# A change to a kernel

A Trainium2 kernel in raw Bass. Each change is traced through the code before it is run; then its result is given, and at the end why.

## The inputs

The reference program's inputs, by name, type and shape:

~~~text
L0_attn_x: float32 [16, 256, 128]
L0_attn_Wq: float32 [128, 128]
L0_attn_bq: float32 [128]
L0_attn_Wk: float32 [128, 128]
L0_attn_bk: float32 [128]
L0_attn_Wv: float32 [128, 128]
L0_attn_bv: float32 [128]
L0_attn_Wo: float32 [128, 128]
L0_attn_bo: float32 [128]
L0_ffn_gate_w: float32 [32, 128]
L0_ffn_gate_bias: float32 [32]
L0_ffn_expert_gate: float32 [32, 64, 128]
L0_ffn_expert_up: float32 [32, 64, 128]
L0_ffn_expert_down: float32 [32, 128, 64]
L0_ffn_shared_gate: float32 [128, 128]
L0_ffn_shared_up: float32 [128, 128]
L0_ffn_shared_down: float32 [128, 128]
~~~

## The kernel

This version passes the check below. Parts that the changes do not touch are left out, as marked.

~~~python
import concourse.bass as bass
from concourse import mybir
from contextlib import ExitStack
TOKENS, DIM = 4096, 128
SEQ, HEADS, HEAD_DIM = 256, 16, 8
EXPERTS, INTER = 32, 64
EXPERT_GROUPS, TOP_K, TOP_GROUPS = 4, 8, 2
ROUTED_SCALING = 2.5
LN_EPS = 1e-5
GROUP = 512
GROUPS = TOKENS // GROUP
TILES = GROUP // 128
SEQS = GROUP // SEQ
CHUNK = 64
CHUNKS = SEQ // CHUNK
QUADS = HEADS // 4
BLOCKS = EXPERTS * INTER // 128 + 1
ROUTED = BLOCKS - 1
PIECES = 4
PIECE = ROUTED // PIECES
SLOTS = BLOCKS
HEAD_SLOTS = 5
LAG = 3
POOL_LOWS = (9, 10, 11)
VECTOR_LOWS = BLOCKS - len(POOL_LOWS)
CONST_COLS = {"ident": 128, "block": 128, "tri": 64, "ones": 16, "lower": 16, "head": 4}
def attention_moe_kernel(nc, xT_d, x_d, attn_w_d, attn_cols_d, bo_d, gate_bias_d,
                         up_d, down_d, const_d, out_d):
    F32, F32R = mybir.dt.float32, mybir.dt.float32r
    ALU = mybir.AluOpType
    ACT = mybir.ActivationFunctionType
    AX = mybir.AxisListType
    ctx = ExitStack()
    with ctx:
        def sb(name, shape, dt=F32):
            return ctx.enter_context(nc.sbuf_tensor(name, shape, dt))
        def sem(name):
            return ctx.enter_context(nc.semaphore(name))
        const = sb("const", [128, sum(CONST_COLS.values())])
        at, views = 0, {}
        for name, n in CONST_COLS.items():
            views[name] = const[:, at:at + n]
            at += n
        ident, block_mask, tri = views["ident"], views["block"], views["tri"]
        head_ones, lower, in_quad = views["ones"], views["lower"], views["head"]
        attn_w = sb("attn_w", [128, 4 * DIM + EXPERTS])
        wqT, wkT, wvT, woT = (attn_w[:, i * DIM:(i + 1) * DIM] for i in range(4))
        gate_wT = attn_w[:, 4 * DIM:4 * DIM + EXPERTS]
        attn_cols = sb("attn_cols", [128, 3])
        row_bias = sb("row_bias", [128, DIM])
        gate_bias = sb("gate_bias", [128, EXPERTS])
        bv_wide = sb("bv_wide", [128, 128])
        gate_hi = sb("gate_hi", [128, BLOCKS * 128], F32R)
        gate_lo = sb("gate_lo", [128, BLOCKS * 128], F32R)
        up_hi = sb("up_hi", [128, BLOCKS * 128], F32R)
        up_lo = sb("up_lo", [128, BLOCKS * 128], F32R)
        down_hi = sb("down_hi", [128, BLOCKS * 128], F32R)
        down_lo = sb("down_lo", [128, BLOCKS * 128], F32R)
        neg_half = sb("neg_half", [128, TILES])
        NC = SEQS * CHUNKS
        xT = sb("xT", [128, NC, 2, CHUNK])
        xT_once = xT[:, :, 0, :]
        qT, kT = sb("qT", [128, GROUP]), sb("kT", [128, GROUP])
        k_sum = sb("k_sum", [128, GROUP])
        q_heads = sb("q_heads", [128, 4, GROUP])
        v_pair = sb("v_pair", [128, SEQS * CHUNKS * QUADS, 4, 16])
        k_twice = sb("k_twice", [128, SEQS, CHUNKS - 1, 128])
        kv_blocks = sb("kv_blocks", [128, SEQS, CHUNKS - 1, 128])
        probs = sb("probs", [128, SEQS, QUADS, CHUNKS, 2, CHUNK])
        inv_den = sb("inv_den", [128, TILES * HEADS])
        inv_wide = sb("inv_wide", [128, TILES * HEADS, HEAD_DIM])
        inv_denT = sb("inv_denT", [128, GROUP])
        attnT = sb("attnT", [128, GROUP])
        x_tok = sb("x_tok", [128, TILES, DIM])
        resid = sb("resid", [128, TILES, DIM])
        stats = sb("stats", [128, TILES, 6])
        mean_var = sb("mean_var", [128, TILES, 2])
        var1, rstd1 = sb("var1", [128, TILES]), sb("rstd1", [128, TILES])
        x1 = [sb(f"x1_{u}", [128, TILES, DIM]) for u in range(2)]
        x1T = sb("x1T", [128, GROUP])
        x1_hi = [sb(f"x1_hi{u}", [128, GROUP], F32R) for u in range(2)]
        x1_lo = [sb(f"x1_lo{u}", [128, GROUP], F32R) for u in range(2)]
        NE = TILES * EXPERTS
        NG = TILES * EXPERT_GROUPS
# ... lines 85 to 104 left out
        var2, rstd2 = sb("var2", [128, TILES]), sb("rstd2", [128, TILES])
        out_sb = sb("out_sb", [128, TILES, DIM])
        gate_raw = weight_wide[:, :, :].rearrange("p b t -> p (b t)")[:, 0:BLOCKS * 128]
        up_raw = sb("up_raw", [128, BLOCKS * 128])[:, :]
        down_raw = sb("down_raw", [128, BLOCKS * 128])[:, :]
        weight_d = nc.dram_tensor("weight_d", (2, EXPERTS, GROUP), F32).ap()
        banks = [ctx.enter_context(nc.psum_tensor(f"bank{i}", [128, 512], F32)) for i in range(8)]
        up_banks = banks[0:3]
        y_bank = banks[3]
        mid_banks = banks[4:6]
        work_bank = banks[6]
        o_bank = banks[7]
        seq_banks = (o_bank, work_bank)
        apart, const_loaded, zeroed, w_attn_loaded = (sem(n) for n in ("apart", "const_loaded", "zeroed", "w_attn_loaded"))
        gate_loaded, up_loaded, down_loaded, gate_split, up_split, down_split, setup_chain = (
            sem(n) for n in ("gate_loaded", "up_loaded", "down_loaded", "gate_split", "up_split", "down_split", "setup_chain"))
        bias_mm, bias_done, xT_loaded, q_proj = (sem(n) for n in ("bias_mm", "bias_done", "xT_loaded", "q_proj"))
        q_exp, k_proj, k_exp, q_masked = (sem(n) for n in ("q_exp", "k_proj", "k_exp", "q_masked"))
        v_proj, v_copied, kT_turned = (sem(n) for n in ("v_proj", "v_copied", "kT_turned"))
        kT_copied, kv_ready, kv_copied, k_scanned = (sem(n) for n in ("kT_copied", "kv_ready", "kv_copied", "k_scanned"))
        qk_sum_done, scores_ready, probs_done, o_ready = (sem(n) for n in ("qk_sum_done", "scores_ready", "probs_done", "o_ready"))
        den_ready, inv_done, inv_widened, inv_turned = (sem(n) for n in ("den_ready", "inv_done", "inv_widened", "inv_turned"))
        inv_copied, attn_done, proj_ready, x_tok_loaded = (sem(n) for n in ("inv_copied", "attn_done", "proj_ready", "x_tok_loaded"))
        x_bias_done, resid_done, ln_chain, var1_done = (sem(n) for n in ("x_bias_done", "resid_done", "ln_chain", "var1_done"))
        rstd1_done, x1_done, x1_turned, x1T_copied = (sem(n) for n in ("rstd1_done", "x1_done", "x1_turned", "x1T_copied"))
        x1_hi_done, x1_lo_done, gate_ready, gate_exp = (sem(n) for n in ("x1_hi_done", "x1_lo_done", "gate_ready", "gate_exp"))
        route_chain, weight_done, weight_turned, weightT_copied = (sem(n) for n in ("route_chain", "weight_done", "weight_turned", "weightT_copied"))
        weight_written, g_ready, u_ready, silu_done = (sem(n) for n in ("weight_written", "g_ready", "u_ready", "silu_done"))
        gated_done, hidden_done, down_done, y_copied = (sem(n) for n in ("gated_done", "hidden_done", "down_done", "y_copied"))
        hidden_hi_done, hidden_lo_done, pool_lo_done = (sem(n) for n in ("hidden_hi_done", "hidden_lo_done", "pool_lo_done"))
        y_turned, resid2_done, ln2_chain, var2_done = (sem(n) for n in ("y_turned", "resid2_done", "ln2_chain", "var2_done"))
        rstd2_done, out_done, out_stored = (sem(n) for n in ("rstd2_done", "out_done", "out_stored"))
        wide_loaded = [sem(f"wide_loaded{p}") for p in range(PIECES)]
        def reached(count):
            return max(count, 0) if isinstance(count, int) else count
        def vector_lows(n):
            return n + 1 - sum(i <= n for i in POOL_LOWS)
        def schedule(slot, eng):
            def run(slots, g, u, **what):
                for n in slots:
                    slot(n, g, u, **what)
            every, head, rest = range(SLOTS), range(HEAD_SLOTS), range(HEAD_SLOTS, SLOTS)
            run(every, -2, 0, ffn=False, mid=False, front=True, tail=False)
            run(every, -1, 1, ffn=False, mid=True, front=True, tail=False)
            run(head, 0, 0, ffn=True, mid=True, front=True, tail=False)
            for g in range(GROUPS - 2):
                u = g % 2
                run(rest, g, u, ffn=True, mid=True, front=True, tail=False)
                run(head, g + 1, 1 - u, ffn=True, mid=True, front=True, tail=True)
            last = GROUPS - 1
            run(rest, last - 1, 0, ffn=True, mid=True, front=False, tail=False)
            run(head, last, 1, ffn=True, mid=False, front=False, tail=True)
            run(rest, last, 1, ffn=True, mid=False, front=False, tail=False)
            run(head, last + 1, 0, ffn=False, mid=False, front=False, tail=True)
        block = ctx.enter_context(nc.Block())
        @block.sync
        def _(sp):
            sp.dma_start(attn_w[:, :], attn_w_d).then_inc(w_attn_loaded, 16)
            sp.dma_start(attn_cols[:, :], attn_cols_d).then_inc(w_attn_loaded, 16)
            def address(value):
                return value if isinstance(value, int) else sp.snap(value)
            def slot(n, g, u, ffn, mid, front, tail):
                m, f = g + 1, g + 2
                if front and n == 5:
                    at = address(f * (2 * GROUP))
                    sp.wait_ge(v_proj, reached(SEQS * f))
                    sp.sem_inc(apart, 1)
                    sp.dma_start(xT[:, :, :, :].rearrange("p c j t -> p (c j t)"), xT_d[:, bass.ds(at, 2 * GROUP)]
                                 ).then_inc(xT_loaded, 16)
                if mid and n == 0:
                    at = address(m * GROUP)
                    sp.wait_ge(x_bias_done, reached(m))
                    sp.sem_inc(apart, 1)
                    sp.dma_start(x_tok[:, :, :], x_d[bass.ds(at, GROUP), :].rearrange("(a p) c -> p a c", p=128)
                                 ).then_inc(x_tok_loaded, 16)
                if isinstance(g, int) and g == -2 and n == 5:
                    sp.dma_start(const[:, :], const_d).then_inc(const_loaded, 16)
                    sp.dma_start(row_bias[:, :], bo_d.partition_broadcast(128)).then_inc(const_loaded, 16)
                    sp.dma_start(gate_bias[:, :], gate_bias_d.partition_broadcast(128)).then_inc(const_loaded, 16)
                    sp.dma_start(gate_raw, up_d[:, 0:BLOCKS * 128]).then_inc(gate_loaded, 16)
                    sp.dma_start(up_raw, up_d[:, BLOCKS * 128:2 * BLOCKS * 128]).then_inc(up_loaded, 16)
                    sp.dma_start(down_raw, down_d).then_inc(down_loaded, 16)
                if tail and n == 4:
                    t = g - 1
                    at = address(t * GROUP)
                    sp.wait_ge(out_done, reached(t + 1))
                    sp.sem_inc(apart, 1)
                    sp.dma_start(out_d[bass.ds(at, GROUP), :].rearrange("(a p) c -> p a c", p=128),
                                 out_sb[:, :, :]).then_inc(out_stored, 16)
                if ffn and n in (5, 9):
                    load_wide(2 + (n - 5) // 4, g, u)
                if mid and n == 14:
                    for p in range(PIECES):
                        sp.wait_ge(wide_loaded[p], reached(32 * m))
                        sp.sem_inc(apart, 1)
                    sp.wait_ge(weightT_copied, reached(m + 1))
                    sp.sem_inc(apart, 1)
                    sp.dma_start(weight_d[1 - u], weightT[:, :]).then_inc(weight_written, 16)
                if mid and n == 16:
                    for p in range(2):
                        load_wide(p, m, 1 - u)
# ... lines 206 to 221 left out
        def _(pe):
            def mm(out, lhsT, rhs, start=True, stop=True, **k):
                return nc.tensor.matmul(out, lhsT, rhs, start=start, stop=stop, **k)
            pe.wait_ge(w_attn_loaded, 32)
            pe.wait_ge(setup_chain, 1)
            mm(mid_banks[0][:, 0:DIM], bv_wide[:, :], woT).then_inc(bias_mm, 1)
            def up(n, g, u):
                if n == 0:
# ... lines 230 to 235 left out
                for k, hi, lo, ready in ((2 * n, gate_hi, gate_lo, g_ready), (2 * n + 1, up_hi, up_lo, u_ready)):
# ... lines 237 to 248 left out
                    mm(out, hi[:, cols], x1_lo[u][:, :], start=False, stop=False)
                    mm(out, lo[:, cols], x1_hi[u][:, :], start=False).then_inc(ready, 1)
            def down(n, g):
                if n in POOL_LOWS:
# ... lines 253 to 262 left out
                mm(y_bank[:, :], down_lo[:, cols], hidden_hi[h][:, :], start=False, stop=n == BLOCKS - 1
                   ).then_inc(down_done, 1)
            def scores(m, pair):
                b, q = divmod(2 * pair, QUADS)
                if pair == 0:
                    if isinstance(m, int) and m == 0:
                        pe.wait_ge(bias_done, 1)
                    pe.wait_ge(k_exp, reached(m + 1))
                    pe.wait_ge(q_masked, reached(m + 1))
                    pe.wait_ge(gate_exp, reached(m))
                    pe.wait_ge(weightT_copied, reached(m))
                else:
                    pe.wait_ge(probs_done, reached(SEQS * QUADS * m + 2 * pair))
                for c in range(CHUNKS):
                    t = slice(b * SEQ + c * CHUNK, b * SEQ + (c + 1) * CHUNK)
                    for half in range(2):
                        for i in range(2):
                            rows = slice(32 * (q + i), 32 * (q + i) + 32)
                            last = mm(mid_banks[i][64 * half:64 * half + 64, 128 * c:128 * c + 128],
                                      kT[rows, t], q_heads[rows, half:4:2, t])
                            if c == CHUNKS - 1 and half == 1:
                                last.then_inc(scores_ready, 1)
            def between_chunks(m, b):
                if b == 0:
                    pe.wait_ge(k_exp, reached(m + 1))
                    pe.wait_ge(q_exp, reached(m + 1))
                    pe.wait_ge(kv_copied, reached(SEQS * (m + 1)))
                for c in range(CHUNKS - 1):
                    t = slice(b * SEQ + (c + 1) * CHUNK, (b + 1) * SEQ)
                    mm(o_bank[:, t], kv_blocks[:, b, c, :], qT[:, t], start=c == 0, stop=False,
                       skip_group_check=True)
            def within_chunks(m, b):
                pe.wait_ge(probs_done, reached(SEQS * QUADS * m + QUADS * (b + 1)))
                for c in range(CHUNKS):
                    t = slice(b * SEQ + c * CHUNK, b * SEQ + (c + 1) * CHUNK)
                    for pair in range(2):
                        for q in range(QUADS):
                            v = v_pair[:, (b * CHUNKS + c) * QUADS + q, 2 * pair:2 * pair + 2, :]
                            last = mm(o_bank[32 * q:32 * q + 32, t], v, probs[:, b, q, c, pair, :],
                                      start=False, stop=pair == 1, skip_group_check=True)
                if b == SEQS - 1:
                    last.then_inc(o_ready, 1)
            def slot(n, g, u, ffn, mid, front, tail):
                m, f = g + 1, g + 2
                if tail and n == 0:
                    down(BLOCKS - LAG, g - 1)
                if ffn:
# ... lines 310 to 312 left out
                if mid and n == 10:
                    pe.wait_ge(x1T_copied, reached(m + 1))
                    pe.wait_ge(resid_done, reached(m + 1))
                    for i in range(TILES):
                        last = mm(mid_banks[0][:, EXPERTS * i:EXPERTS * (i + 1)],
                                  x1T[:, 128 * i:128 * i + 128], gate_wT)
                    last.then_inc(gate_ready, 1)
                if ffn and n >= LAG:
                    down(n - LAG, g)
                if tail and n == 3:
                    t = g - 1
                    pe.wait_ge(kv_copied, reached(SEQS * min(t + 3, GROUPS) if isinstance(t, int) else SEQS * (t + 3)))
                    pe.wait_ge(y_copied, reached(t + 1))
                    for i in range(TILES):
# ... lines 327 to 335 left out
                if mid and n == 2:
                    between_chunks(m, 1)
                    pe.wait_ge(qk_sum_done, reached(m + 1))
                    pe.wait_ge(probs_done, reached(SEQS * QUADS * m + 7))
                    for i in range(TILES):
                        last = mm(mid_banks[0][:, HEADS * i:HEADS * i + HEADS],
# ... lines 342 to 345 left out
                if mid and n == 4:
                    pe.wait_ge(inv_widened, reached(m + 1))
                    pe.wait_ge(probs_done, reached(SEQS * QUADS * (m + 1)))
                    for i in range(TILES):
                        wide = inv_wide[:, HEADS * i:HEADS * (i + 1), :].rearrange("p h d -> p (h d)")
                        last = nc.tensor.transpose(mid_banks[1][:, 128 * i:128 * i + 128], wide, ident)
                    last.then_inc(inv_turned, 1)
                if mid and n == 6:
                    pe.wait_ge(attn_done, reached(m + 1))
                    for i in range(TILES):
                        last = mm(mid_banks[0][:, 128 * i:128 * i + 128], attnT[:, 128 * i:128 * i + 128], woT)
                    last.then_inc(proj_ready, 1)
                if mid and n == 9:
                    pe.wait_ge(x1_done, reached(m + 1))
                    pe.wait_ge(inv_copied, reached(m + 1))
                    for i in range(TILES):
                        last = nc.tensor.transpose(mid_banks[1][:, 128 * i:128 * i + 128],
                                                   x1[1 - u][:, i, :], ident)
                    last.then_inc(x1_turned, 1)
                if front and n == 10:
                    pe.wait_ge(attn_done, reached(f))
                    pe.wait_ge(xT_loaded, reached(16 * (f + 1)))
                    mm(o_bank[:, :], wkT, xT_once).then_inc(k_proj, 1)
                    pe.wait_ge(resid2_done, reached(f - 1))
                    pe.wait_ge(kv_copied, reached(SEQS * f))
                    mm(work_bank[:, :], wqT, xT_once).then_inc(q_proj, 1)
                if front and n == 11:
                    for b in range(SEQS):
                        if b == 0:
                            pe.wait_ge(k_exp, reached(f + 1))
                        else:
                            pe.wait_ge(q_exp, reached(f + 1))
                        for c in range(CHUNKS):
                            x = xT[:, b * CHUNKS + c, :, :].rearrange("p j t -> p (j t)")
                            last = mm(seq_banks[b][:, 128 * c:128 * c + 128], x, wvT)
                        last.then_inc(v_proj, 1)
                if front and n == 13:
                    if isinstance(g, int) and g == -2:
                        pe.wait_ge(const_loaded, 48)
                    for b in range(SEQS):
                        pe.wait_ge(v_copied, reached(SEQS * f + b + 1))
                        pe.sem_inc(apart, 1)
                        for c in range(CHUNKS - 1):
                            k = kT[:, b * SEQ + c * CHUNK:b * SEQ + (c + 1) * CHUNK]
                            last = nc.tensor.transpose(seq_banks[b][0:CHUNK, 128 * c:128 * c + 128], k, ident)
                        last.then_inc(kT_turned, 1)
                if mid and n == 14:
                    pe.wait_ge(weight_done, reached(m + 1))
                    pe.wait_ge(x1_hi_done, reached(m + 1))
                    for i in range(TILES):
                        last = nc.tensor.transpose(mid_banks[1][0:EXPERTS, 128 * i:128 * i + 128],
                                                   weight[:, EXPERTS * i:EXPERTS * (i + 1)], ident)
                    last.then_inc(weight_turned, 1)
                if front and n == 15:
                    for b in range(SEQS):
                        pe.wait_ge(kT_copied, reached(SEQS * f + b + 1))
                        for c in range(CHUNKS - 1):
                            first = (b * CHUNKS + c) * QUADS
                            last = mm(seq_banks[b][:, 128 * c:128 * c + 128], k_twice[:, b, c, :],
                                      v_pair[:, first:first + QUADS, 0:4:3, :])
                        last.then_inc(kv_ready, 1)
                if front and n >= 15:
                    scores(f, n - 15)
            schedule(slot, pe)
        @block.scalar
        def _(act):
            act.wait_ge(w_attn_loaded, 32)
            def high_part(n, g):
                if n == 0:
                    act.wait_ge(gated_done, reached(BLOCKS * g + 1))
                else:
                    act.wait_ge(hidden_done, reached(ROUTED * g + n))
                act.wait_ge(down_done, reached(BLOCKS * g + (n - 2 if n >= 3 else {0: -1, 1: 0, 2: -2}[n])))
                nc.scalar.activation(hidden_hi[n % 3][:, :], units[n % 3][:, :], ACT.Copy
                                     ).then_inc(hidden_hi_done, 1)
            def slot(n, g, u, ffn, mid, front, tail):
                m, f = g + 1, g + 2
                if tail and n == 3:
                    t = g - 1
                    act.wait_ge(down_done, reached(BLOCKS * (t + 1)))
                    act.wait_ge(y_turned, reached(t))
                    nc.scalar.activation(yT[:, :], y_bank[:, :], ACT.Copy).then_inc(y_copied, 1)
                if ffn:
                    act.wait_ge(g_ready, reached(BLOCKS * g + n + 1))
# ... lines 430 to 437 left out
                if mid and n == 4:
                    act.wait_ge(inv_turned, reached(m + 1))
                    act.wait_ge(attn_done, reached(m))
                    nc.scalar.activation(inv_denT[:, :], mid_banks[1][:, :], ACT.Copy).then_inc(inv_copied, 1)
                if mid and n == 9:
                    act.wait_ge(x1_turned, reached(m + 1))
                    act.wait_ge(gate_ready, reached(m))
                    act.wait_ge(x1_lo_done, reached(m))
                    nc.scalar.activation(x1T[:, :], mid_banks[1][:, :], ACT.Copy).then_inc(x1T_copied, 1)
                    act.wait_ge(u_ready, reached(BLOCKS * (m - 1) + 1))
                    nc.scalar.activation(x1_hi[1 - u][:, :], mid_banks[1][:, :], ACT.Copy
# ... lines 449 to 454 left out
                if front and n == 10:
                    act.wait_ge(k_proj, reached(f + 1))
                    act.wait_ge(o_ready, reached(f))
                    act.wait_ge(kT_turned, reached(SEQS * f))
                    act.wait_ge(k_scanned, reached(SEQS * f))
                    nc.scalar.activation(kT[:, :], o_bank[:, :], ACT.Exp, bias=attn_cols[:, 1:2]).then_inc(k_exp, 1)
                    act.wait_ge(q_proj, reached(f + 1))
                    act.wait_ge(qk_sum_done, reached(f))
                    nc.scalar.activation(qT[:, :], work_bank[:, :], ACT.Exp, bias=attn_cols[:, 0:1]
                                         ).then_inc(q_exp, 1)
                if front and n in (11, 12):
                    b = n - 11
                    act.wait_ge(v_proj, reached(SEQS * f + b + 1))
                    if b == 0:
                        act.wait_ge(zeroed, 1)
                        act.wait_ge(kv_ready, reached(SEQS * f))
                    first = b * CHUNKS * QUADS
                    for half in range(2):
                        rows, dims = slice(64 * half, 64 * half + 64), slice(HEAD_DIM * half, HEAD_DIM * (half + 1))
                        last = nc.scalar.activation(
                            v_pair[rows, first:first + CHUNKS * QUADS, 0:4:3, dims],
                            seq_banks[b][rows, :].rearrange("p (a j d) -> p a j d", j=2, d=16)[:, :, :, dims], ACT.Copy)
                    last.then_inc(v_copied, 1)
                if front and n in (12, 13):
                    if n == 12:
                        act.wait_ge(q_exp, reached(f + 1))
                        act.wait_ge(const_loaded, 48)
                    for j in (2 * (n - 12), 2 * (n - 12) + 1):
                        last = nc.scalar.activation(q_heads[:, j, :], qT[:, :], ACT.Copy, scale=in_quad[:, j:j + 1])
                    if n == 13:
                        last.then_inc(q_masked, 1)
                if front and n == 13:
                    for b in range(SEQS):
                        act.wait_ge(kT_turned, reached(SEQS * f + b + 1))
                        for half in range(2):
                            last = nc.scalar.activation(
                                k_twice[64 * half:64 * half + 64, b, :, :].rearrange("p c t -> p (c t)"),
                                seq_banks[b][0:CHUNK, 0:128 * (CHUNKS - 1)], ACT.Copy)
                        last.then_inc(kT_copied, 1)
                if mid and n == 14:
                    act.wait_ge(weight_turned, reached(m + 1))
                    act.wait_ge(weight_written, reached(16 * m))
                    nc.scalar.activation(weightT[:, :], mid_banks[1][0:EXPERTS, :], ACT.Copy
                                         ).then_inc(weightT_copied, 1)
                if tail and n == 0:
                    high_part(BLOCKS - 1, g - 1)
                if ffn and n >= 1:
                    high_part(n - 1, g)
                if isinstance(g, int) and g == -2 and n == 14:
                    act.wait_ge(gate_loaded, 16)
                    nc.scalar.activation(gate_hi[:, :], gate_raw, ACT.Copy).then_inc(gate_split, 1)
                if isinstance(g, int) and g == -2 and n == 15:
                    act.wait_ge(up_loaded, 16)
                    nc.scalar.activation(up_hi[:, :], up_raw, ACT.Copy).then_inc(up_split, 1)
                if isinstance(g, int) and g == -1 and n == 2:
                    act.wait_ge(down_loaded, 16)
                    nc.scalar.activation(down_hi[:, :], down_raw, ACT.Copy).then_inc(down_split, 1)
            schedule(slot, act)
        @block.vector
        def _(dve):
            V = nc.vector
            dve.wait_ge(w_attn_loaded, 32)
            V.tensor_copy(bv_wide[:, :], attn_cols[:, 2:3].to_broadcast([128, 128])).then_inc(setup_chain, 1)
            V.memset(neg_half[:, :], -0.5).then_inc(setup_chain, 1)
            dve.sem_inc(resid2_done, 1)
# ... lines 520 to 523 left out
            def low_part(n, g):
                dve.wait_ge(hidden_hi_done, reached(BLOCKS * g + n + 1))
                V.tensor_tensor(hidden_lo[n % 3][:, :], units[n % 3][:, :],
                                hidden_hi[n % 3][:, :].bitcast(F32), ALU.subtract).then_inc(hidden_lo_done, 1)
            def masked_probs(m, pair):
                for i in (2 * pair, 2 * pair + 1):
                    b, q = divmod(i, QUADS)
                    dve.wait_ge(scores_ready, reached(SEQS * QUADS * m + i + 1))
                    if i == 0:
                        dve.wait_ge(o_ready, reached(m))
                    V.tensor_tensor(probs[:, b, q, :, :, :].rearrange("p c j s -> p (c j) s"),
                                    mid_banks[i % 2][:, :].rearrange("p (c s) -> p c s", s=CHUNK),
                                    tri.unsqueeze(1).to_broadcast([128, 2 * CHUNKS, CHUNK]), ALU.mult
                                    ).then_inc(probs_done, 1)
            NORM_LINKS = 2
            def norm_stats(rows, st, mv, var, chain, base, done):
                for i in range(TILES):
                    last = V.bn_stats(st[:, i, :], rows[:, i, :])
                last.then_inc(chain, 1)
                dve.wait_ge(chain, reached(base + 1))
                dve.sem_inc(apart, 1)
                for i in range(TILES):
                    last = V.bn_aggr(mv[:, i, :], st[:, i, :])
                last.then_inc(chain, 1)
                dve.wait_ge(chain, reached(base + NORM_LINKS))
                V.tensor_scalar(var[:, :], mv[:, :, 1], LN_EPS, None, ALU.add).then_inc(done, 1)
            def normalise(dst, rows, mv, rstd, done):
                for i in range(TILES):
                    last = V.tensor_scalar(dst[:, i, :], rows[:, i, :], mv[:, i, 0:1], rstd[:, i:i + 1],
                                           ALU.subtract, ALU.mult)
                last.then_inc(done, 1)
            ROUTE_LINKS = 15
            def by_tile(a):
                return a[:, :].rearrange("p (a e) -> p a e", a=TILES)
            def by_group(a):
                return a[:, :].rearrange("p (k e) -> p k e", k=NG)
            def linked(ins, m, number):
                ins.then_inc(route_chain, 1)
                dve.wait_ge(route_chain, reached(ROUTE_LINKS * m + number))
                dve.sem_inc(apart, 1)
            def expert_scores(m):
                dve.wait_ge(gate_exp, reached(m + 1))
                linked(V.tensor_scalar(exp_neg[:, :], exp_neg[:, :], 1.0, None, ALU.add), m, 1)
                linked(V.reciprocal(score[:, :], exp_neg[:, :]), m, 2)
                linked(V.tensor_tensor(by_tile(choice), by_tile(score),
                                       gate_bias[:, :].unsqueeze(1).to_broadcast([128, TILES, EXPERTS]), ALU.add), m, 3)
            def group_tops(m):
                for k in range(NG):
                    last = V.max(top_of_group[:, k, :], by_group(choice)[:, k, :])
                linked(last, m, 4)
# ... lines 574 to 608 left out
            def slot(n, g, u, ffn, mid, front, tail):
# ... lines 610 to 627 left out
                if mid and n == 3:
# ... lines 629 to 632 left out
                    V.tensor_copy(inv_wide[:, :, :], inv_den[:, :].unsqueeze(2).to_broadcast(
                        [128, TILES * HEADS, HEAD_DIM])).then_inc(inv_widened, 1)
                if tail and n == 4:
                    t = g - 1
                    dve.wait_ge(rstd2_done, reached(t + 1))
                    normalise(out_sb, out_sb, mean_var2, rstd2, out_done)
                if mid and n == 5:
                    dve.wait_ge(o_ready, reached(m + 1))
                    dve.wait_ge(inv_copied, reached(m + 1))
                    dve.wait_ge(proj_ready, reached(m))
                    V.tensor_tensor(attnT[:, :], o_bank[:, :], inv_denT[:, :], ALU.mult).then_inc(attn_done, 1)
                if mid and n == 6:
                    dve.wait_ge(proj_ready, reached(m + 1))
# ... lines 646 to 655 left out
                    normalise(x1[1 - u], resid, mean_var, rstd1, x1_done)
                if front and n == 11:
                    dve.wait_ge(k_exp, reached(f + 1))
                    dve.wait_ge(den_ready, reached(f))
                    for b in range(SEQS):
                        k = kT[:, b * SEQ:(b + 1) * SEQ]
                        V.tensor_tensor_scan(k_sum[:, b * SEQ:(b + 1) * SEQ], k, k, 0.0, ALU.add, ALU.bypass
                                             ).then_inc(k_scanned, 1)
                if front and n == 15:
                    for b in range(SEQS):
                        dve.wait_ge(kv_ready, reached(SEQS * f + b + 1))
                        if b == 0:
                            dve.wait_ge(o_ready, reached(f))
                        V.tensor_tensor(kv_blocks[:, b, :, :],
                                        seq_banks[b][:, 0:128 * (CHUNKS - 1)].rearrange("p (c d) -> p c d", d=128),
                                        block_mask.unsqueeze(1).to_broadcast([128, CHUNKS - 1, 128]), ALU.mult
                                        ).then_inc(kv_copied, 1)
                if front and n >= 15:
                    masked_probs(f, n - 15)
                if mid and n == 10:
                    expert_scores(m)
                    group_tops(m)
                if mid and n == 11:
                    masked_experts(m)
                if mid and n == 12:
                    expert_weights(m)
# ... lines 682 to 687 left out
        def _(pool):
            G = nc.gpsimd
            G.memset(v_pair[:, :, :, :], 0.0).then_inc(zeroed, 1)
            def slot(n, g, u, ffn, mid, front, tail):
                m, f = g + 1, g + 2
                if ffn and n >= 1:
                    if (n - 1) % PIECE == 0:
                        pool.wait_ge(wide_loaded[(n - 1) // PIECE], reached(32 * (g + 1)))
                    pool.wait_ge(gated_done, reached(BLOCKS * g + n + 1))
                    G.tensor_tensor(units[n % 3][:, :], units[n % 3][:, :],
                                    weight_wide[:, (n - 1) % (2 * PIECE), :], ALU.mult
                                    ).then_inc(hidden_done, 1)
                if mid and n == 3:
                    pool.wait_ge(x_tok_loaded, reached(16 * (m + 1)))
                    pool.wait_ge(x1_done, reached(m))
                    pool.wait_ge(bias_done, 1)
                    G.tensor_tensor(resid[:, :, :], x_tok[:, :, :],
                                    row_bias[:, :].unsqueeze(1).to_broadcast([128, TILES, DIM]), ALU.add
                                    ).then_inc(x_bias_done, 1)
                if tail and n == 3:
                    t = g - 1
                    pool.wait_ge(var2_done, reached(t + 1))
                    pool.wait_ge(out_done, reached(t))
                    G.tensor_tensor(rstd2[:, :], var2[:, :], neg_half[:, :], ALU.pow).then_inc(rstd2_done, 1)
                if mid and n == 6:
                    pool.wait_ge(setup_chain, 2)
                    pool.wait_ge(var1_done, reached(m + 1))
                    pool.wait_ge(x1_done, reached(m))
                    G.tensor_tensor(rstd1[:, :], var1[:, :], neg_half[:, :], ALU.pow).then_inc(rstd1_done, 1)
                if mid and n == 9:
                    pool.wait_ge(x1T_copied, reached(m + 1))
                    pool.wait_ge(x1_hi_done, reached(m + 1))
                    pool.wait_ge(u_ready, reached(BLOCKS * (m - 1) + 1))
                    G.tensor_tensor(x1_lo[1 - u][:, :], x1T[:, :], x1_hi[1 - u][:, :].bitcast(F32), ALU.subtract
                                    ).then_inc(x1_lo_done, 1)
                if front and n == 12:
                    pool.wait_ge(k_scanned, reached(SEQS * (f + 1)))
                    pool.wait_ge(q_exp, reached(f + 1))
                    G.tensor_tensor(k_sum[:, :], k_sum[:, :], qT[:, :], ALU.mult).then_inc(qk_sum_done, 1)
                if ffn and n - 1 in POOL_LOWS:
                    pool.wait_ge(hidden_hi_done, reached(BLOCKS * g + n))
                    b = (n - 1) % 3
                    G.tensor_tensor(hidden_lo[b][:, :], units[b][:, :], hidden_hi[b][:, :].bitcast(F32), ALU.subtract
                                    ).then_inc(pool_lo_done, 1)
                if isinstance(g, int) and g == -2 and n == 14:
                    pool.wait_ge(gate_split, 1)
                    G.tensor_tensor(gate_lo[:, :], gate_raw, gate_hi[:, :].bitcast(F32), ALU.subtract
                                    ).then_inc(gate_split, 1)
                if isinstance(g, int) and g == -2 and n == 15:
                    pool.wait_ge(up_split, 1)
                    G.tensor_tensor(up_lo[:, :], up_raw, up_hi[:, :].bitcast(F32), ALU.subtract
                                    ).then_inc(up_split, 1)
                if isinstance(g, int) and g == -1 and n == 10:
                    pool.wait_ge(down_split, 1)
                    G.tensor_tensor(down_lo[:, :], down_raw, down_hi[:, :].bitcast(F32), ALU.subtract
                                    ).then_inc(down_split, 1)
            schedule(slot, pool)
def _constants():
# ... lines 746 to 748 left out
    parts = {
        "ident": p == np.arange(128)[None, :],
        "block": head == np.arange(128)[None, :] // HEAD_DIM,
        "tri": p % CHUNK <= np.arange(CHUNK)[None, :],
        "ones": head == np.arange(HEADS)[None, :],
        "lower": (np.arange(16)[None, :] % 4 < np.arange(16)[None, :] // 4) & (p >= 0),
        "head": head % 4 == np.arange(4)[None, :],
    }
    return np.concatenate([parts[n] for n in CONST_COLS], axis=1).astype(np.float32)
def kernel(**inputs):
    import numpy as np
    import concourse.bacc as bacc
    from concourse.bass_utils import run_bass_kernel_spmd
    a = {k: np.asarray(v) for k, v in inputs.items()}
    x = a["L0_attn_x"].reshape(TOKENS, DIM)
    def up_layout(routed, shared):
        return np.concatenate([shared, routed.reshape(EXPERTS * INTER, DIM)], axis=0).T
    def down_layout(routed, shared):
        rows = np.concatenate([shared.T, routed.transpose(0, 2, 1).reshape(EXPERTS * INTER, DIM)], axis=0)
        return rows.reshape(BLOCKS, 128, DIM).transpose(1, 0, 2).reshape(128, BLOCKS * DIM)
    arrays = {
        "xT_in": np.repeat(x.T.reshape(DIM, TOKENS // CHUNK, 1, CHUNK), 2, axis=2).reshape(DIM, 2 * TOKENS),
        "x_in": x,
        "attn_w_in": np.concatenate([a["L0_attn_Wq"].T, a["L0_attn_Wk"].T, a["L0_attn_Wv"].T, a["L0_attn_Wo"].T,
                                     a["L0_ffn_gate_w"].T], axis=1),
        "attn_cols_in": np.stack([a["L0_attn_bq"], a["L0_attn_bk"], a["L0_attn_bv"]], axis=1),
        "bo_in": a["L0_attn_bo"],
        "gate_bias_in": a["L0_ffn_gate_bias"],
        "up_in": np.concatenate([up_layout(a["L0_ffn_expert_gate"], a["L0_ffn_shared_gate"]),
                                 up_layout(a["L0_ffn_expert_up"], a["L0_ffn_shared_up"])], axis=1),
        "down_in": down_layout(a["L0_ffn_expert_down"], a["L0_ffn_shared_down"]),
        "const_in": _constants(),
    }
    arrays = {k: np.ascontiguousarray(v) for k, v in arrays.items()}
    nc = bacc.Bacc("TRN2", target_bir_lowering=False, num_devices=1)
    F32 = mybir.dt.float32
    args = [nc.dram_tensor(k, v.shape, F32, kind="ExternalInput").ap() for k, v in arrays.items()]
    out = nc.dram_tensor("out_dram", (TOKENS, DIM), F32, kind="ExternalOutput").ap()
    attention_moe_kernel(nc, *args, out)
    r = run_bass_kernel_spmd(nc, [arrays], core_ids=[0])
    return r.results[0]["out_dram"].reshape(TOKENS // SEQ, SEQ, DIM)
~~~

## The check

Each version is built for the chip and then run in the instruction-level simulator with its race detector on. The run must end, and the outputs must be finite and agree with the reference within bounds. A version can fail by a data race, a semaphore race, a deadlock, NaN or inf, wrong values, a read of memory that it has not written, or a refusal by the build. The simulator fills memory that was never written with NaN and refuses most reads of bytes that still belong to an earlier tile.

## Change 1, to the kernel above

~~~diff
--- before.py
+++ after.py
@@ -57,14 +57,13 @@
         down_hi = sb("down_hi", [128, BLOCKS * 128], F32R)
         down_lo = sb("down_lo", [128, BLOCKS * 128], F32R)
         neg_half = sb("neg_half", [128, TILES])
-        NC = SEQS * CHUNKS
-        xT = sb("xT", [128, NC, 2, CHUNK])
-        xT_once = xT[:, :, 0, :]
+        xT = sb("xT", [128, GROUP])
         qT, kT = sb("qT", [128, GROUP]), sb("kT", [128, GROUP])
         k_sum = sb("k_sum", [128, GROUP])
         q_heads = sb("q_heads", [128, 4, GROUP])
         v_pair = sb("v_pair", [128, SEQS * CHUNKS * QUADS, 4, 16])
-        k_twice = sb("k_twice", [128, SEQS, CHUNKS - 1, 128])
+        v_tok = sb("v_tok", [128, TILES, DIM])
+        k_tok = sb("k_tok", [128, TILES, DIM])
         kv_blocks = sb("kv_blocks", [128, SEQS, CHUNKS - 1, 128])
         probs = sb("probs", [128, SEQS, QUADS, CHUNKS, 2, CHUNK])
         inv_den = sb("inv_den", [128, TILES * HEADS])
@@ -120,7 +119,7 @@
             sem(n) for n in ("gate_loaded", "up_loaded", "down_loaded", "gate_split", "up_split", "down_split", "setup_chain"))
         bias_mm, bias_done, xT_loaded, q_proj = (sem(n) for n in ("bias_mm", "bias_done", "xT_loaded", "q_proj"))
         q_exp, k_proj, k_exp, q_masked = (sem(n) for n in ("q_exp", "k_proj", "k_exp", "q_masked"))
-        v_proj, v_copied, kT_turned = (sem(n) for n in ("v_proj", "v_copied", "kT_turned"))
+        v_proj, v_copied, v_spread, kT_turned = (sem(n) for n in ("v_proj", "v_copied", "v_spread", "kT_turned"))
         kT_copied, kv_ready, kv_copied, k_scanned = (sem(n) for n in ("kT_copied", "kv_ready", "kv_copied", "k_scanned"))
         qk_sum_done, scores_ready, probs_done, o_ready = (sem(n) for n in ("qk_sum_done", "scores_ready", "probs_done", "o_ready"))
         den_ready, inv_done, inv_widened, inv_turned = (sem(n) for n in ("den_ready", "inv_done", "inv_widened", "inv_turned"))
@@ -166,11 +165,10 @@
             def slot(n, g, u, ffn, mid, front, tail):
                 m, f = g + 1, g + 2
                 if front and n == 5:
-                    at = address(f * (2 * GROUP))
+                    at = address(f * GROUP)
                     sp.wait_ge(v_proj, reached(SEQS * f))
                     sp.sem_inc(apart, 1)
-                    sp.dma_start(xT[:, :, :, :].rearrange("p c j t -> p (c j t)"), xT_d[:, bass.ds(at, 2 * GROUP)]
-                                 ).then_inc(xT_loaded, 16)
+                    sp.dma_start(xT[:, :], xT_d[:, bass.ds(at, GROUP)]).then_inc(xT_loaded, 16)
                 if mid and n == 0:
                     at = address(m * GROUP)
                     sp.wait_ge(x_bias_done, reached(m))
@@ -293,11 +291,12 @@
                        skip_group_check=True)
             def within_chunks(m, b):
                 pe.wait_ge(probs_done, reached(SEQS * QUADS * m + QUADS * (b + 1)))
+                pe.wait_ge(v_spread, reached(SEQS * m + b + 1))
                 for c in range(CHUNKS):
                     t = slice(b * SEQ + c * CHUNK, b * SEQ + (c + 1) * CHUNK)
                     for pair in range(2):
                         for q in range(QUADS):
-                            v = v_pair[:, (b * CHUNKS + c) * QUADS + q, 2 * pair:2 * pair + 2, :]
+                            v = v_pair[:, (b * CHUNKS + 2 * (c % 2) + c // 2) * QUADS + q, 2 * pair:2 * pair + 2, :]
                             last = mm(o_bank[32 * q:32 * q + 32, t], v, probs[:, b, q, c, pair, :],
                                       start=False, stop=pair == 1, skip_group_check=True)
                 if b == SEQS - 1:
@@ -365,19 +364,19 @@
                 if front and n == 10:
                     pe.wait_ge(attn_done, reached(f))
                     pe.wait_ge(xT_loaded, reached(16 * (f + 1)))
-                    mm(o_bank[:, :], wkT, xT_once).then_inc(k_proj, 1)
+                    mm(o_bank[:, :], wkT, xT[:, :]).then_inc(k_proj, 1)
                     pe.wait_ge(resid2_done, reached(f - 1))
                     pe.wait_ge(kv_copied, reached(SEQS * f))
-                    mm(work_bank[:, :], wqT, xT_once).then_inc(q_proj, 1)
+                    mm(work_bank[:, :], wqT, xT[:, :]).then_inc(q_proj, 1)
                 if front and n == 11:
                     for b in range(SEQS):
                         if b == 0:
                             pe.wait_ge(k_exp, reached(f + 1))
                         else:
                             pe.wait_ge(q_exp, reached(f + 1))
-                        for c in range(CHUNKS):
-                            x = xT[:, b * CHUNKS + c, :, :].rearrange("p j t -> p (j t)")
-                            last = mm(seq_banks[b][:, 128 * c:128 * c + 128], x, wvT)
+                        for i in range(2):
+                            t = slice(SEQ * b + 128 * i, SEQ * b + 128 * i + 128)
+                            last = mm(seq_banks[b][:, 128 * i:128 * i + 128], xT[:, t], wvT)
                         last.then_inc(v_proj, 1)
                 if front and n == 13:
                     if isinstance(g, int) and g == -2:
@@ -385,9 +384,9 @@
                     for b in range(SEQS):
                         pe.wait_ge(v_copied, reached(SEQS * f + b + 1))
                         pe.sem_inc(apart, 1)
-                        for c in range(CHUNKS - 1):
-                            k = kT[:, b * SEQ + c * CHUNK:b * SEQ + (c + 1) * CHUNK]
-                            last = nc.tensor.transpose(seq_banks[b][0:CHUNK, 128 * c:128 * c + 128], k, ident)
+                        for i in range(2):
+                            t = slice(SEQ * b + 128 * i, SEQ * b + 128 * i + 128)
+                            last = nc.tensor.transpose(seq_banks[b][:, SEQ + 128 * i:SEQ + 128 * i + 128], kT[:, t], ident)
                         last.then_inc(kT_turned, 1)
                 if mid and n == 14:
                     pe.wait_ge(weight_done, reached(m + 1))
@@ -397,13 +396,13 @@
                                                    weight[:, EXPERTS * i:EXPERTS * (i + 1)], ident)
                     last.then_inc(weight_turned, 1)
                 if front and n == 15:
-                    for b in range(SEQS):
-                        pe.wait_ge(kT_copied, reached(SEQS * f + b + 1))
-                        for c in range(CHUNKS - 1):
-                            first = (b * CHUNKS + c) * QUADS
-                            last = mm(seq_banks[b][:, 128 * c:128 * c + 128], k_twice[:, b, c, :],
-                                      v_pair[:, first:first + QUADS, 0:4:3, :])
-                        last.then_inc(kv_ready, 1)
+                    pe.wait_ge(v_copied, reached(SEQS * (f + 1)))
+                    pe.wait_ge(kT_copied, reached(SEQS * (f + 1)))
+                    for b, c in ((0, 0), (1, 1), (1, 0), (0, 1), (0, 2), (1, 2)):
+                        rows, i = slice(64 * (c % 2), 64 * (c % 2) + 64), 2 * b + c // 2
+                        last = mm(seq_banks[b][:, 128 * c:128 * c + 128], k_tok[rows, i, :], v_tok[rows, i, :])
+                        if c == 2:
+                            last.then_inc(kv_ready, 1)
                 if front and n >= 15:
                     scores(f, n - 15)
             schedule(slot, pe)
@@ -466,15 +465,22 @@
                     b = n - 11
                     act.wait_ge(v_proj, reached(SEQS * f + b + 1))
                     if b == 0:
+                        act.wait_ge(kv_ready, reached(SEQS * f))
+                    nc.scalar.activation(v_tok[:, 2 * b:2 * b + 2, :].rearrange("p i c -> p (i c)"),
+                                         seq_banks[b][:, 0:SEQ], ACT.Copy).then_inc(v_copied, 1)
+                    if b == 0:
                         act.wait_ge(zeroed, 1)
-                        act.wait_ge(kv_ready, reached(SEQS * f))
-                    first = b * CHUNKS * QUADS
+                        act.wait_ge(o_ready, reached(f))
+                    act.wait_ge(v_copied, reached(SEQS * f + b + 1))
                     for half in range(2):
-                        rows, dims = slice(64 * half, 64 * half + 64), slice(HEAD_DIM * half, HEAD_DIM * (half + 1))
-                        last = nc.scalar.activation(
-                            v_pair[rows, first:first + CHUNKS * QUADS, 0:4:3, dims],
-                            seq_banks[b][rows, :].rearrange("p (a j d) -> p a j d", j=2, d=16)[:, :, :, dims], ACT.Copy)
-                    last.then_inc(v_copied, 1)
+                        for odd in range(2):
+                            rows, dims = slice(64 * half, 64 * half + 64), slice(HEAD_DIM * half, HEAD_DIM * (half + 1))
+                            first = (b * CHUNKS + 2 * odd) * QUADS
+                            last = nc.scalar.activation(
+                                v_pair[rows, first:first + 2 * QUADS, 0:4:3, dims],
+                                v_tok[64 * odd:64 * odd + 64, 2 * b:2 * b + 2, :].rearrange(
+                                    "p i (q j d) -> p (i q) j d", j=2, d=16)[:, :, :, dims], ACT.Copy)
+                    last.then_inc(v_spread, 1)
                 if front and n in (12, 13):
                     if n == 12:
                         act.wait_ge(q_exp, reached(f + 1))
@@ -486,11 +492,8 @@
                 if front and n == 13:
                     for b in range(SEQS):
                         act.wait_ge(kT_turned, reached(SEQS * f + b + 1))
-                        for half in range(2):
-                            last = nc.scalar.activation(
-                                k_twice[64 * half:64 * half + 64, b, :, :].rearrange("p c t -> p (c t)"),
-                                seq_banks[b][0:CHUNK, 0:128 * (CHUNKS - 1)], ACT.Copy)
-                        last.then_inc(kT_copied, 1)
+                        nc.scalar.activation(k_tok[:, 2 * b:2 * b + 2, :].rearrange("p i c -> p (i c)"),
+                                             seq_banks[b][:, SEQ:2 * SEQ], ACT.Copy).then_inc(kT_copied, 1)
                 if mid and n == 14:
                     act.wait_ge(weight_turned, reached(m + 1))
                     act.wait_ge(weight_written, reached(16 * m))
@@ -767,7 +770,7 @@
         rows = np.concatenate([shared.T, routed.transpose(0, 2, 1).reshape(EXPERTS * INTER, DIM)], axis=0)
         return rows.reshape(BLOCKS, 128, DIM).transpose(1, 0, 2).reshape(128, BLOCKS * DIM)
     arrays = {
-        "xT_in": np.repeat(x.T.reshape(DIM, TOKENS // CHUNK, 1, CHUNK), 2, axis=2).reshape(DIM, 2 * TOKENS),
+        "xT_in": x.T,
         "x_in": x,
         "attn_w_in": np.concatenate([a["L0_attn_Wq"].T, a["L0_attn_Wk"].T, a["L0_attn_Wv"].T, a["L0_attn_Wo"].T,
                                      a["L0_ffn_gate_w"].T], axis=1),
~~~

### Trace

1. Hunks in order.
- xT becomes [128, 512]; `NC`, `xT_once` and `k_twice` go; `v_tok` and `k_tok` [128, 4, 128] come.
- Semaphore `v_spread` is added.
- The SP load of xT moves 512 columns at `f * GROUP`.
- `within_chunks` waits on `v_spread` and indexes v_pair by `2 * (c % 2) + c // 2`.
- K and Q projections read `xT[:, :]`; the V projection makes two 128-token tiles per sequence in columns 0:256.
- The kT transposes write columns 256:512 of each sequence bank.
- The kv matmuls use 64 rows of `k_tok`/`v_tok`, in a listed order.
- ACT copies V to `v_tok`, then spreads it to `v_pair`; it copies K to `k_tok`.
- `xT_in` is `x.T`.

2. Shapes. `x.T` is 128 × 4096; the last load has f = 7, columns 3584:4096, within bounds. The overwrite of xT waits for `v_proj` at 2f. PE issues the K, Q and V projections in that order and matmuls complete in program order, so the second `v_proj` of a group covers all reads. Two [128, 512] fp32 tiles replace `k_twice` (3 KiB per partition) while xT shrinks by 2 KiB; the total falls by 1 KiB. One more semaphore is small.

3. V tiles. For b=1, i=1, tokens 384:512 land in columns 128:256 of `work_bank`. Partitions 0-63 hold chunk 2, partitions 64-127 chunk 3, so partition half `odd` and tile i mean chunk c = 2i + odd. The copy takes `seq_banks[b][:, 0:SEQ]`, 256 columns, into `v_tok[:, 2b:2b+2, :]`. Every byte read was written by the two matmuls.

4. Spread index. `first = (b * CHUNKS + 2 * odd) * QUADS` with 8 entries numbered (i q). Chunk c=1 of b=0 has odd=1, i=0: entries 8..11. `within_chunks` for c=1 reads (0 + 2 + 0)·4 + q = 8 + q. Chunk 2 reads (0 + 0 + 1)·4 = 4 + q, written by odd=0, i=1. Chunk 3 of b=1 reads (4 + 2 + 1)·4 = 28 + q, the last quad of 32. The source view merges i (step 128, 2) and q (step 32, 4) into one step of 32, count 8. Both sides are 64 × 8 × 2 × 8. Partition starts are 0 or 64. The mapping agrees.

5. Does the spread read `v_tok` too early on its own engine? The copy increments `v_copied` to 2f+b+1 and `act.wait_ge(v_copied, reached(SEQS * f + b + 1))` stands before the spread. For f=0, b=0 that is 1; for f=7, b=1 it is 16. The read-after-write is ordered.

6. v_pair's unwritten positions are Pool's zeros. ACT waits `zeroed` 1 before the first spread, and PE waits `v_spread`, so the memset reaches PE transitively. The overwrite waits `o_ready` at f, after all `within_chunks` of group f−1. That point lies no later than DVE's slot 5 use of `o_ready`, so slot 11 does not close a circle. Only the fourth spread activation increments `v_spread`; ACT is strict FIFO, which covers the other three. The wait values are 2m+1 and 2m+2, matching one increment per b.

7. Reuse of `v_tok`: the write for group f waits `kv_ready` at 2f, covering the kv matmuls of f−1. Earlier spreads on ACT are covered too: slot 10 waits `o_ready` at f, and `o_ready` follows PE's `v_spread` wait. `k_tok` is written in slot 13, after the same `kv_ready` wait.

8. PSUM between engines. Transposes into columns 256:512 share the bank with ACT's V read, and PE first waits `v_copied` for that b. The later spread reads SBUF only. ACT's read of 256:512 waits `kT_turned`. Both kv banks are written only after `v_copied` and `kT_copied` reach 2(f+1). In group 0 those are 2 and 2. The transposes now read all of kT; PE passed `k_exp` f+1 in slot 11, and kT's overwrite waits `kT_turned` at 2f.

9. Kv values. `k_tok[rows, i, :]` and `v_tok[rows, i, :]` use rows 64·(c%2), i = 2b + c//2: (1,2) gives rows 0:64, i=3, tokens 384:448, which is chunk 2 of sequence 1. The product is K transposed times V over 64 tokens. The removed form doubled K over two partition halves and split V's head halves between them, giving the same sum. Start partitions 0 and 64 match on both operands, and fp32 with 64 rows is legal.

10. `kv_ready` is raised by (0,2), then by (1,2). At the first, bank 0's (0,0) and (0,1) are earlier in PE order. DVE reads bank 0 while PE may write bank 1; different banks. For b=1, (1,2) is last.

11. Row tiles: can two kv matmuls meet in one bank? (1,1) uses rows 64:128 into `work_bank`; next (1,0) uses rows 0:64 into `work_bank`. Likewise (0,1) then (0,2) in `o_bank`. The Trainium skill's PSUM page states that different row tiles may not access one bank together, and no wait stands between them. This is a real exposure on silicon. The columns are disjoint (128:256 against 0:128, then 256:384), and the TensorE page has matmuls starting and completing in program order. A check that orders one engine's instructions by its queue would raise nothing; one that models row-tile overlap would report a bank conflict. The existing `scores` ties each row tile to its own bank between waits, so it does not settle this.

12. Written bits: each kv matmul has start=True and adds nothing, so clearing the bank's bits harms no sum. `between_chunks` starts its own group in `o_bank` later with start at c == 0.

13. Slots partly left out (other uses of `v_copied`, and the call site of `within_chunks`) cannot be inspected; nothing printed contradicts the counts.

14. Weighing. Data mapping, counts and reuse all close. The riskiest new access is the adjacent pair (1,1), (1,0) into `work_bank` from different row tiles, closed only by PE program order over disjoint columns. A bank conflict (B) is the alternative if the detector models overlapping row tiles. The forecast is a pass with moderate confidence.

Verdict before the run: it passes the check (chance of passing: 61 in 100).

### Result

The version failed with a data race.

~~~text
PsumBankConflict: PSUM bank conflict (core 0): PE WRITE(bank6) and the earlier PE WRITE(bank6) both use PSUM bank 6, partitions 0-31, and nothing orders them: the earlier instruction is PE instruction #13 and engine PE is only synchronized with PE instructions through #11. PSUM collision: two Tensor Engine matmuls from different row tiles (stationary operands at SBUF partitions 64 and 0, tiling mode 64x128) write the same PSUM bank quadrant (partitions 0-127 and 0-127) without ordering. The PE array runs different row tiles of one tiling mode concurrently; on trn2 this is NRT error 1004 (PSUM_COLLISION) at 4 or more fp32 columns per matmul and silently wrong sums at 1-2 columns.
Prior Instruction I-450 :  PE Matmult out=[dt.float32@bank6_set+128:[[512, 128], [1, 128]]] in=[dt.float32@v_tok_set+33024:[[512, 64], [1, 128]], dt.float32@k_tok_set+33024:[[512, 64], [1, 128]]] start_tensor_calc=True stop_tensor_calc=True tile_size=(64, 128) tile_position=(64, 0) 
Current Instruction I-451 :  PE Matmult out=[dt.float32@bank6_set:[[512, 128], [1, 128]]] in=[dt.float32@v_tok_set+256:[[512, 64], [1, 128]], dt.float32@k_tok_set+256:[[512, 64], [1, 128]]] start_tensor_calc=True stop_tensor_calc=True tile_size=(64, 128) tile_position=(0, 0) 
~~~

## Trying a fix

Step 11 found this fault: bank6 is `work_bank`, prior instruction I-450 at row position 64 is (1,1), current I-451 at row 0 is (1,0). The repair gives each row tile its own bank; `o_bank`, likewise shared by (0,1) and (0,2), is mended too.

~~~diff
--- before.py
+++ after.py
@@ -399,8 +399,8 @@
                     pe.wait_ge(v_copied, reached(SEQS * (f + 1)))
                     pe.wait_ge(kT_copied, reached(SEQS * (f + 1)))
-                    for b, c in ((0, 0), (1, 1), (1, 0), (0, 1), (0, 2), (1, 2)):
+                    for b, c in ((0, 0), (0, 2), (1, 0), (1, 2), (0, 1), (1, 1)):
                         rows, i = slice(64 * (c % 2), 64 * (c % 2) + 64), 2 * b + c // 2
-                        last = mm(seq_banks[b][:, 128 * c:128 * c + 128], k_tok[rows, i, :], v_tok[rows, i, :])
-                        if c == 2:
+                        last = mm(seq_banks[c % 2][:, 128 * i:128 * i + 128], k_tok[rows, i, :], v_tok[rows, i, :])
+                        if b == 1 and c > 0:
                             last.then_inc(kv_ready, 1)
                 if front and n >= 15:
@@ -666,12 +666,14 @@
                                              ).then_inc(k_scanned, 1)
                 if front and n == 15:
-                    for b in range(SEQS):
-                        dve.wait_ge(kv_ready, reached(SEQS * f + b + 1))
-                        if b == 0:
+                    for odd in range(2):
+                        dve.wait_ge(kv_ready, reached(SEQS * f + odd + 1))
+                        if odd == 0:
                             dve.wait_ge(o_ready, reached(f))
-                        V.tensor_tensor(kv_blocks[:, b, :, :],
-                                        seq_banks[b][:, 0:128 * (CHUNKS - 1)].rearrange("p (c d) -> p c d", d=128),
-                                        block_mask.unsqueeze(1).to_broadcast([128, CHUNKS - 1, 128]), ALU.mult
-                                        ).then_inc(kv_copied, 1)
+                        for b in range(SEQS):
+                            last = V.tensor_tensor(
+                                kv_blocks[:, b, odd:CHUNKS - 1:2, :],
+                                seq_banks[odd][:, SEQ * b:SEQ * b + 128 * (2 - odd)].rearrange("p (c d) -> p c d", d=128),
+                                block_mask.unsqueeze(1).to_broadcast([128, 2 - odd, 128]), ALU.mult)
+                        last.then_inc(kv_copied, 1)
                 if front and n >= 15:
                     masked_probs(f, n - 15)
~~~

Even chunks fill the four 128-column blocks of `o_bank` from rows 0, odd chunks two blocks of `work_bank` from rows 64, so no bank sees two row tiles. Both semaphores keep two increments per group, and the printed consumers of `kv_copied` wait for both. The new risk is `kv_ready` raised from two row tiles, as `scores_ready` already is, and the stepped output slice. Later faults hidden by the first remain possible; a pass is likely. Chance of passing: 83 in 100.

The patched version passed the check.

The run confirms that the regrouping by row tile cures the conflict, on both banks, and that the regrouped DVE reads agree with it; it was not run on a chip. No wait was added. It gives up the listed order, whose row halves alternated up to the last matmul, and each increment of `kv_ready` and `kv_copied` now stands for the even or the odd chunks instead of for one sequence. "no bank sees two row tiles" holds for the kv loop: `scores` puts two into each of `mid_banks`, with a `probs_done` wait between pairs. No other printed place needs mending.

## Why change 1 failed

The deciding rule is in the Trainium skill's PSUM page: different row tiles may not access one bank at the same time, and software must synchronise them. Issue order in one queue does not. The passing kernel was protected because its kv matmuls read all 128 rows of `k_twice` and `v_pair`, so there was no second row tile. A chip would be harmed, since each of these matmuls writes 128 fp32 columns.

The trace in hindsight. Step 11 had the exact pair and called it "a real exposure on silicon". It then left the verdict to how a checker might model one queue, and step 14 called the pair "closed only by PE program order over disjoint columns". Neither closes it. The rule is per bank and quadrant, so disjoint columns do not help. In-order start and completion still allows overlap: the TensorE page shows row tiles starting about 4 ns apart.

The printed rows `64 * (c % 2)`, the output bank `seq_banks[b]` and the absence of a `wait_ge` in the loop were enough to forecast a bank conflict. The `scores` code also pointed that way: within a pair it gives each row tile its own `mid_banks[i]`, and it waits on `probs_done` before the next pair. The patched version applies the first half of that pattern with `seq_banks[c % 2]`.

Step 10 calls the banks 0 and 1; those are indices into `seq_banks`, which are banks 7 and 6. The space count in step 2 and the index mapping in step 4 hold on recount.

To carry over. When a change splits matmuls over parts of the partitions of their operands, list row tile and output bank for each one; different row tiles of one tiling mode into the same bank and quadrant need a wait or an explicit drain between them, whatever the issue order or columns.
